# A change to a kernel

A Trainium2 kernel in raw Bass. Each change is traced through the code before it is run; then its result is given, and at the end why.

## The inputs

From the reference program:

~~~python
kernel_name = 'mk_dlrm_tower_d1_rec_r8_7f5029'
~~~

The reference program's inputs, by name, type and shape:

~~~text
dense_ctx: float32 [512, 16]
ids: int32 [512, 39]
tbl_0: float32 [125000, 32]
tbl_1: float32 [1000, 32]
tbl_2: float32 [1250, 32]
tbl_3: float32 [1000, 32]
tbl_4: float32 [1250, 32]
tbl_5: float32 [1250, 32]
tbl_6: float32 [12500, 32]
tbl_7: float32 [1250, 32]
tbl_8: float32 [1250, 32]
tbl_9: float32 [125000, 32]
tbl_10: float32 [1250, 32]
tbl_11: float32 [12500, 32]
tbl_12: float32 [1250, 32]
tbl_13: float32 [12500, 32]
tbl_14: float32 [12500, 32]
tbl_15: float32 [125000, 32]
tbl_16: float32 [1250, 32]
tbl_17: float32 [1000, 32]
tbl_18: float32 [125000, 32]
tbl_19: float32 [125000, 32]
tbl_20: float32 [1250, 32]
tbl_21: float32 [1250, 32]
tbl_22: float32 [12500, 32]
tbl_23: float32 [1250, 32]
tbl_24: float32 [1000, 32]
tbl_25: float32 [12500, 32]
tbl_26: float32 [1000, 32]
tbl_27: float32 [12500, 32]
tbl_28: float32 [1000, 32]
tbl_29: float32 [125000, 32]
tbl_30: float32 [1000, 32]
tbl_31: float32 [12500, 32]
tbl_32: float32 [1250, 32]
tbl_33: float32 [1250, 32]
tbl_34: float32 [1000, 32]
tbl_35: float32 [1250, 32]
tbl_36: float32 [12500, 32]
tbl_37: float32 [12500, 32]
tbl_38: float32 [1000, 32]
W_top1: float32 [757, 512]
b_top1: float32 [512]
W_top2: float32 [512, 256]
b_top2: float32 [256]
W_top3: float32 [256, 1]
L0_rec_w: float32 [32, 741, 32]
~~~

## The kernel

This version passes the check below.

~~~python
import concourse.bass as bass
from concourse import mybir
from contextlib import ExitStack
F = 39
D = 32
B = 512
P = 128
BT = B // P
Q = P // D
NBLK = (F + Q - 1) // Q
ROWS = [125000, 1000, 1250, 1000, 1250, 1250, 12500, 1250, 1250, 125000, 1250, 12500, 1250, 12500, 12500, 125000, 1250,
        1000, 125000, 125000, 1250, 1250, 12500, 1250, 1000, 12500, 1000, 12500, 1000, 125000, 1000, 12500, 1250, 1250,
        1000, 1250, 12500, 12500, 1000]
KH = 125
ORDER = sorted(range(F), key=lambda f: ROWS[f])[:Q]
ORDER += [f for f in range(F) if f not in ORDER]
J = max(ROWS[f] for f in ORDER[:Q]) // KH
NPAIR = F * (F - 1) // 2
DENSE = 16
H1, H2 = 512, 256
def pair_index(i, j):
    return i * F - i * (i + 1) // 2 + (j - i - 1)
def plan():
    chunks = []
    for f in range(F):
        n = f // Q
        cross = [(m, [(f, tuple(range(Q)))]) for m in range(n)]
        for m in range(0, n - 1, 2):
            chunks.append((f, cross[m:m + 2]))
        if n % 2:
            if f % 2:
                chunks.append((f, [(n - 1, [(f - 1, tuple(range(Q)))]), cross[n - 1]]))
            elif f == F - 1:
                chunks.append((f, [cross[n - 1], (n, [(Q * n + 1, (0,)), (Q * n + 2, (1,)), (Q * n, (2,))])]))
        if f % Q == Q - 1:
            a = Q * n
            chunks.append((f, [(n, [(a + 1, (0, 2, 3))]), (n, [(a + 2, (0,)), (a, (3,)), (a + 3, (2,))])]))
    return chunks
CHUNKS = plan()
TILES = [t for _, tiles in CHUNKS for t in tiles]
PARTS = [(m, f, qs) for m, parts in TILES for f, qs in parts]
NT, NW = len(TILES), len(PARTS)
FIRST_TILE = [sum(len(t) for _, t in CHUNKS[:k]) for k in range(len(CHUNKS) + 1)]
FIRST_PART = [sum(len(p) for _, t in CHUNKS[:k] for _, p in t) for k in range(len(CHUNKS) + 1)]
PIECE = 15
NPIECE = (NW + PIECE - 1) // PIECE
WC = PIECE * P // Q
ROWS_T = P // Q
KT = (NT + ROWS_T - 1) // ROWS_T
NBATCH = (NT + Q - 1) // Q
TBUF, WRING, EHL, NAT = 3, 3, 3, 3
PRODS = 5
NFIRST = 21
FLUSH = (2, 4, 5)
def z_row(t, q):
    return t // ROWS_T, D * (t % Q) + Q * ((t % ROWS_T) // Q) + q
def batch_of(t):
    return t // Q
def last_chunk_of(batch):
    last = min(Q * batch + Q, NT) - 1
    return next(k for k in range(len(CHUNKS)) if FIRST_TILE[k + 1] > last)
def steps():
    out = [("table",), ("onehot", 0), ("table low",), ("onehot", 1)]
    for j in range(J):
        if j + 2 < J:
            out.append(("onehot", j + 2))
        out.append(("slice", j))
        if j == 0:
            out.append(("consts",))
    out += [("weights", 0), ("picked",), ("weights", 1), ("hot low",)]
    piece = 2
    layer1 = [(done, (use, m)) for use, done in enumerate(FLUSH) for m in range(H1 // P)]
    next_layer1 = 0
    first_use = [next((k for k, c in enumerate(CHUNKS) if any(g == f for _, p in c[1] for g, _ in p)), len(CHUNKS))
                 for f in range(F)]
    need = [min(first_use[f:]) for f in range(F)]
    split, stack = Q, 0
    def stacked():
        nonlocal stack
        out.append(("feature", stack))
        stack += 1
        if stack > Q and (stack % Q == 0 or stack == F):
            out.append(("block", (stack - 1) // Q))
    for k in range(len(CHUNKS)):
        while split < F and need[split] <= k + AHEAD_SPLIT:
            if split - stack >= EHL - 1:
                stacked()
            else:
                out.append(("split", split))
                split += 1
        while stack < F and need[stack] <= k + AHEAD_STACK:
            stacked()
        if piece < NPIECE and k % W_CHUNKS == 0:
            out.append(("weights", piece))
            piece += 1
        out.append(("chunk", k))
        if layer1 and k >= max(last_chunk_of(layer1[0][0] * ROWS_T // Q - 1) + 5, next_layer1):
            out.append(("layer1", *layer1.pop(0)[1]))
            next_layer1 = k + LAYER1_GAP
    for _, unit in layer1:
        out.append(("layer1", *unit))
    return out
LAYER1_GAP = 3
TOP_AT = 30
W_CHUNKS = 2
WBUF = 2
AHEAD_SPLIT = 5
AHEAD_STACK = 3
STEPS = steps()
SPARE = [s for s in STEPS if s[0] in ("feature", "block", "layer1")]
USE = {s: n for n, s in enumerate(SPARE)}
EARLY = sum(s in USE for s in STEPS[:STEPS.index(("chunk", 0))])
def bank_of(n):
    return 0 if n >= EARLY else n % (1 + 2 * TBUF)
def use_before(n):
    return max((m for m in range(n) if bank_of(m) == bank_of(n)), default=None)
def tower(nc, dense_t, ids_t, tables, hot_ids, hot_rows, pick_c, w_dense, w1_z, w1_dense, b1_t, w2_t, b2_t, w3_t, ident_c, select_c, out):
    fp32 = mybir.dt.float32
    fp32r = mybir.dt.float32r
    bf16 = mybir.dt.bfloat16
    fp16 = mybir.dt.float16
    int32 = mybir.dt.int32
    ALU = mybir.AluOpType
    ACT = mybir.ActivationFunctionType
    w_split = nc.dram_tensor("w_split", (NPIECE, 2, P, WC), fp32, kind="Internal").ap()
    ctx = ExitStack()
    with ctx:
        def sb(name, shape, dt=fp32):
            return ctx.enter_context(nc.sbuf_tensor(name, shape, dt))
        def sem(name):
            return ctx.enter_context(nc.semaphore(name))
        ids = sb("ids_sb", [P, (F - Q) * BT], mybir.dt.int32)
        e_nat = sb("e_nat", [P, NAT, BT, Q, D])
        e_parts = sb("e_parts", [P, EHL, BT, 2, 2, D], fp32r)
        e_stack_first = sb("e_stack_first", [P, NFIRST, B], fp32r)
        e_blk = sb("e_blk", [P, NBLK, B])
        w_raw = sb("w_raw", [P, WBUF, WC])
        w_parts = sb("w_parts", [P, WBUF, 2, WC], fp32r)
        w_ring = sb("w_ring", [P, WRING, PIECE, P], fp32r)
        prod = sb("prod", [P, PRODS, 2, B])
        z = sb("z", [P, KT, B])
        w1 = sb("w1", [P, KT, H1])
        w1d = sb("w1d", [DENSE, H1])
        dense = sb("dense", [DENSE, B])
        w2 = sb("w2", [P, H1 // P, H2])
        w3 = sb("w3", [P, H2 // P])
        b1 = sb("b1", [P, H1 // P])
        b2 = sb("b2", [P, H2 // P])
        h1 = sb("h1", [P, H1 // P, B])
        h2 = prod[:, 0]
        y = prod[0:1, 1, 0, :]
        ident = sb("ident", [P, P])
        select = sb("select", [P, 2 * D - Q])
        ident_r = sb("ident_r", [P, P], fp32r)
        with ExitStack() as early:
            def early_sb(name, shape, dt):
                return early.enter_context(nc.sbuf_tensor(name, shape, dt))
            table = early_sb("table", [KH, Q, J, D], fp32)
            table_parts = early_sb("table_parts", [KH, 3, Q, J, D], bf16)
            hot_ids_16 = early_sb("hot_ids_16", [KH, Q * B], fp16)
            row_of = early_sb("row_of", [KH, J], fp32)
            pick_in = early_sb("pick_in", [P, 2, P], fp32)
            pick = early_sb("pick", [P, 2, P], fp32r)
            e_high_t = early_sb("e_high_t", [P, B], fp32r)
            e_low_t = early_sb("e_low_t", [P, B], fp32r)
        e_stack_late = sb("e_stack_late", [P, F - NFIRST, B], fp32r)
        hot_ids_in = h1[0:KH].rearrange("p a b -> p (a b)").bitcast(int32)
        onehot = z[0:KH].rearrange("p a b -> p (a b)").bitcast(bf16).rearrange("p (a b) -> p a b", a=KT // 2)
        def e_stack(f):
            return e_stack_first[:, f, :] if f < NFIRST else e_stack_late[:, f - NFIRST, :]
        t_ps = [ctx.enter_context(nc.psum_tensor(f"t_ps{i}", [P, 2, B], fp32)) for i in range(TBUF)]
        z_ps = ctx.enter_context(nc.psum_tensor("z_ps", [P, B], fp32))
        spare = ctx.enter_context(nc.psum_tensor("spare", [P, B], fp32))
        h1_ps = [t_ps[m // 2][:, m % 2, :] for m in range(H1 // P)]
        h2_ps = [t_ps[2][:, m, :] for m in range(H2 // P)]
        y_ps = z_ps[0:1, :]
        ids_in = sem("ids_in")
        row_of_in = sem("row_of_in")
        consts_in = sem("consts_in")
        top_in = sem("top_in")
        table_in = sem("table_in")
        hot_ids_arrived = sem("hot_ids_arrived")
        pick_ready = sem("pick_ready")
        table_high = sem("table_high")
        table_rest = sem("table_rest")
        table_mid = sem("table_mid")
        table_low = sem("table_low")
        hot_ids_ready = sem("hot_ids_ready")
        onehot_ready = sem("onehot_ready")
        onehot_used = sem("onehot_used")
        picked_out = sem("picked_out")
        hot_high = sem("hot_high")
        hot_low = sem("hot_low")
        gathered = [sem(f"gathered{f}") for f in range(F)]
        pad_zeroed = sem("pad_zeroed")
        e_high = sem("e_high")
        e_low = sem("e_low")
        spare_filled = sem("spare_filled")
        spare_out = sem("spare_out")
        w_raw_in = [sem(f"w_raw_in{i}") for i in range(WBUF)]
        w_high = sem("w_high")
        w_low = sem("w_low")
        w_saved = [sem(f"w_saved{i}") for i in range(WBUF)]
        w_loaded = [sem(f"w_loaded{i}") for i in range(WRING)]
        t_ready = sem("t_ready")
        prod_ready = sem("prod_ready")
        summed = sem("summed")
        z_out = sem("z_out")
        h1_sum = sem("h1_sum")
        h1_added = sem("h1_added")
        h1_ready = sem("h1_ready")
        h2_sum = sem("h2_sum")
        h2_ready = sem("h2_ready")
        y_sum = sem("y_sum")
        y_ready = sem("y_ready")
        y_stored = sem("y_stored")
        def bank(step):
            at = bank_of(USE[step]) - 1
            return spare[:] if at < 0 else t_ps[at // 2][:, at % 2, :]
        def rows_twice(f):
            rows = e_nat[:, f // Q % NAT, :, f % Q, :]
            return bass.AP(rows.tensor, rows.offset, [rows.ap[0], rows.ap[1], [0, 2], rows.ap[2]])
        block = ctx.enter_context(nc.Block())
        @block.gpsimd
        def _(pool):
            nc.gpsimd.memset(e_blk[P - D:P, NBLK - 1, :], 0.0).then_inc(pad_zeroed, 1)
            pool.wait_ge(ids_in, 16)
            def gather(f):
                if f % Q == 0 and f // Q > NAT:
                    pool.wait_ge(spare_filled, USE["block", f // Q - NAT] + 1)
                for bt in range(BT):
                    at = (f - Q) * BT + bt
                    pool.indirect_dma_start(
                        out=e_nat[:, f // Q % NAT, bt, f % Q, :], out_offset=None, in_=tables[ORDER[f]],
                        in_offset=bass.IndirectOffsetOnAxis(ap=ids[:, at:at + 1], axis=0),
                    ).then_inc(gathered[f], 16)
            for f in range(Q, F):
                gather(f)
        @block.sync
        def _(sp):
            def raw(i):
                sp.dma_start(w_raw[:, i % WBUF, :], w_dense[i]).then_inc(w_raw_in[i % WBUF], 16)
            def load(i):
                sp.wait_ge(w_saved[i % WBUF], 16 * (i // WBUF + 1))
                if i >= WRING:
                    last = PIECE * (i - WRING + 1)
                    sp.wait_ge(t_ready, next(k for k in range(len(CHUNKS)) if FIRST_PART[k + 1] >= last) + 1)
                for s in range(2):
                    piece = w_split[i, s]
                    twice = bass.AP(piece.tensor, piece.offset, [[0, 2], [Q * WC, D], [1, Q * WC]])
                    sp.dma_start(w_ring[2 * D * s:2 * D * (s + 1), i % WRING].bitcast(fp32).rearrange("p a b -> p (a b)"),
                                 twice).then_inc(w_loaded[i % WRING], 16)
            sp.dma_start(ids[:], ids_t).then_inc(ids_in, 16)
            for q in range(Q):
                sp.dma_start(table[:, q], tables[ORDER[q]].rearrange("(p j) x -> p j x", p=KH)).then_inc(table_in, 16)
            every = bass.AP(hot_ids.tensor, hot_ids.offset, [[0, KH], [1, Q * B]])
            sp.dma_start(hot_ids_in, every).then_inc(hot_ids_arrived, 16)
            sp.dma_start(row_of[:], hot_rows).then_inc(row_of_in, 16)
            sp.dma_start(pick_in[:], pick_c).then_inc(consts_in, 16)
            sp.dma_start(ident[:], ident_c).then_inc(consts_in, 16)
            sp.dma_start(select[:], select_c).then_inc(consts_in, 16)
            raw(0)
            raw(1)
            loaded = 0
            for step in STEPS:
                if step[0] == "weights":
                    i = step[1]
                    sp.wait_ge(w_high, i + 1)
                    sp.wait_ge(w_low, i + 1)
                    sp.dma_start(w_split[i].rearrange("s p x -> p s x"),
                                 w_parts[:, i % WBUF].bitcast(fp32)).then_inc(w_saved[i % WBUF], 16)
                    if i + WBUF < NPIECE:
                        raw(i + WBUF)
                    if loaded < min(i, WRING):
                        load(loaded)
                        loaded += 1
                elif step[0] == "chunk":
                    if WRING <= loaded < NPIECE and FIRST_PART[step[1]] >= PIECE * (loaded - WRING + 1):
                        load(loaded)
                        loaded += 1
                    if step[1] == TOP_AT:
                        sp.wait_ge(hot_ids_ready, 1)
                        for tile, source in ((w1, w1_z), (w1d, w1_dense), (dense, dense_t), (w2, w2_t), (w3, w3_t),
                                             (b1, b1_t), (b2, b2_t)):
                            sp.dma_start(tile[:], source).then_inc(top_in, 16)
            sp.wait_ge(y_ready, 1)
            sp.dma_start(out.rearrange("b o -> o b"), y).then_inc(y_stored, 16)
            sp.wait_ge(y_stored, 16)
        @block.scalar
        def _(act):
            z_taken = 0
            top_waited = False
            def take_z():
                nonlocal z_taken
                last = min(ROWS_T // Q * (z_taken + 1), NBATCH)
                act.wait_ge(summed, last)
                nc.scalar.copy(z[:, z_taken, :], z_ps[:]).then_inc(z_out, 1)
                z_taken += 1
            for step in STEPS:
                if step[0] == "weights":
                    i = step[1]
                    act.wait_ge(w_raw_in[i % WBUF], 16 * (i // WBUF + 1))
                    if i >= WBUF:
                        act.wait_ge(w_saved[i % WBUF], 16 * (i // WBUF))
                    nc.scalar.copy(w_parts[:, i % WBUF, 0, :], w_raw[:, i % WBUF, :]).then_inc(w_high, 1)
                elif step[0] == "split":
                    f = step[1]
                    act.wait_ge(gathered[f], 16 * BT)
                    if f - Q >= EHL:
                        act.wait_ge(spare_filled, USE["feature", f - EHL] + 1)
                    nc.scalar.copy(e_parts[:, f % EHL, :, :, 0, :], rows_twice(f)).then_inc(e_high, 1)
                elif step[0] == "feature":
                    f = step[1]
                    act.wait_ge(spare_filled, USE[step] + 1)
                    nc.scalar.copy(e_stack(f), bank(step)).then_inc(spare_out, 1)
                elif step[0] == "table":
                    act.wait_ge(table_in, 16 * Q)
                    nc.scalar.copy(table_parts[:, 0], table[:]).then_inc(table_high, 1)
                    act.wait_ge(table_rest, 1)
                    nc.scalar.copy(table_parts[:, 1], table[:]).then_inc(table_mid, 1)
                elif step[0] == "picked":
                    act.wait_ge(onehot_used, J)
                    nc.scalar.copy(e_blk[:, 0, :], z_ps[:]).then_inc(picked_out, 1)
                    nc.scalar.copy(e_high_t[:], z_ps[:]).then_inc(hot_high, 1)
                elif step[0] == "block":
                    n = step[1]
                    rows = min(F - Q * n, Q) * D
                    act.wait_ge(spare_filled, USE[step] + 1)
                    nc.scalar.copy(e_blk[0:rows, n, :], bank(step)[0:rows, :]).then_inc(spare_out, 1)
                elif step[0] == "layer1" and step[1] == 0:
                    m = step[2]
                    if not top_waited:
                        act.wait_ge(top_in, 16 * 7)
                        top_waited = True
                    act.wait_ge(spare_filled, USE[step] + 1)
                    nc.scalar.activation(h1[:, m, :], spare[:], ACT.Identity, bias=b1[:, m:m + 1]).then_inc(spare_out, 1)
                elif step[0] == "chunk":
                    if z_taken < KT - 1 and step[1] >= last_chunk_of(ROWS_T // Q * (z_taken + 1) - 1) + 3:
                        take_z()
            while z_taken < KT:
                take_z()
            for m in range(H1 // P):
                act.wait_ge(h1_added, m + 1)
                nc.scalar.activation(h1[:, m, :], h1[:, m, :], ACT.Relu).then_inc(h1_ready, 1)
            for m in range(H2 // P):
                act.wait_ge(h2_sum, m + 1)
                nc.scalar.activation(h2[:, m, :], h2_ps[m], ACT.Relu, bias=b2[:, m:m + 1]).then_inc(h2_ready, 1)
            act.wait_ge(y_sum, 1)
            nc.scalar.copy(y, y_ps).then_inc(y_ready, 1)
        @block.vector
        def _(dve):
            dve.wait_ge(pad_zeroed, 1)
            seen = set()
            for step in STEPS:
                if step[0] == "table":
                    dve.wait_ge(table_high, 1)
                    nc.vector.tensor_tensor(table[:], table[:], table_parts[:, 0], ALU.subtract).then_inc(table_rest, 1)
                    dve.wait_ge(hot_ids_arrived, 16)
                    nc.vector.tensor_copy(hot_ids_16[:], hot_ids_in).then_inc(hot_ids_ready, 1)
                    dve.wait_ge(row_of_in, 16)
                elif step[0] == "onehot":
                    j = step[1]
                    dve.wait_ge(hot_ids_ready, 1)
                    if j >= KT // 2:
                        dve.wait_ge(onehot_used, j - KT // 2 + 1)
                    nc.vector.tensor_scalar(onehot[:, j % (KT // 2), :], hot_ids_16[:], row_of[:, j:j + 1], None,
                                            ALU.is_equal).then_inc(onehot_ready, 1)
                elif step[0] == "table low":
                    dve.wait_ge(table_mid, 1)
                    nc.vector.tensor_tensor(table_parts[:, 2], table[:], table_parts[:, 1],
                                            ALU.subtract).then_inc(table_low, 1)
                elif step[0] == "consts":
                    dve.wait_ge(consts_in, 16 * 3)
                    nc.vector.tensor_copy(ident_r[:], ident[:])
                    nc.vector.tensor_copy(pick[:], pick_in[:]).then_inc(pick_ready, 1)
                elif step[0] == "hot low":
                    dve.wait_ge(hot_high, 1)
                    nc.vector.tensor_tensor(e_low_t[:], e_blk[:, 0, :], e_high_t[:].bitcast(fp32),
                                            ALU.subtract).then_inc(hot_low, 1)
                elif step[0] == "weights":
                    i = step[1]
                    dve.wait_ge(w_high, i + 1)
                    nc.vector.tensor_tensor(w_parts[:, i % WBUF, 1, :], w_raw[:, i % WBUF, :],
                                            w_parts[:, i % WBUF, 0, :].bitcast(fp32), ALU.subtract).then_inc(w_low, 1)
                elif step[0] == "split":
                    f = step[1]
                    dve.wait_ge(e_high, f - Q + 1)
                    nc.vector.tensor_tensor(e_parts[:, f % EHL, :, :, 1, :], rows_twice(f),
                                            e_parts[:, f % EHL, :, :, 0, :].bitcast(fp32), ALU.subtract).then_inc(e_low, 1)
                elif step[0] == "chunk":
                    k = step[1]
                    tiles = CHUNKS[k][1]
                    first, n = tiles[0][0], len(tiles)
                    by = e_blk[:, first:first + 2, :]
                    if tiles[-1][0] == first:
                        by = e_blk[:, first:first + 1, :].to_broadcast([P, n, B])
                    dve.wait_ge(t_ready, k + 1)
                    for m in sorted({m for m, _ in tiles} - seen):
                        if m == 0:
                            dve.wait_ge(picked_out, 1)
                        else:
                            dve.wait_ge(spare_out, USE["block", m] + 1)
                        seen.add(m)
                    if k >= PRODS:
                        dve.wait_ge(summed, batch_of(FIRST_TILE[k - PRODS + 1] - 1) + 1)
                    nc.vector.tensor_tensor(prod[:, k % PRODS, 0:n, :], t_ps[k % TBUF][:, 0:n, :], by,
                                            ALU.mult).then_inc(prod_ready, 1)
                elif step[0] == "layer1" and step[1] > 0:
                    m = step[2]
                    dve.wait_ge(spare_filled, USE[step] + 1)
                    nc.vector.tensor_tensor(h1[:, m, :], spare[:], h1[:, m, :], ALU.add).then_inc(spare_out, 1)
            for m in range(H1 // P):
                dve.wait_ge(h1_sum, m + 1)
                nc.vector.tensor_tensor(h1[:, m, :], h1_ps[m], h1[:, m, :], ALU.add).then_inc(h1_added, 1)
        @block.tensor
        def _(pe):
            batches = 0
            def sums(upto):
                nonlocal batches
                while batches < NBATCH and last_chunk_of(batches) < upto:
                    b = batches
                    pe.wait_ge(prod_ready, last_chunk_of(b) + 1)
                    per = ROWS_T // Q
                    if b == 0:
                        pe.wait_ge(hot_high, 1)
                    elif b % per == 0:
                        pe.wait_ge(z_out, b // per)
                    for t in range(Q * b, min(Q * b + Q, NT)):
                        k = next(k for k in range(len(CHUNKS)) if FIRST_TILE[k + 1] > t)
                        g, at = t % Q, Q * (b % per)
                        last = nc.tensor.matmul(z_ps[D * g:D * (g + 1), :], select[:, D - Q - at:2 * D - Q - at],
                                                prod[:, k % PRODS, t - FIRST_TILE[k], :],
                                                start=(b % per == 0), stop=(b % per == per - 1 or t + Q >= NT))
                    last.then_inc(summed, 1)
                    batches += 1
            def spare_free(step):
                if use_before(USE[step]) is not None:
                    pe.wait_ge(spare_out, use_before(USE[step]) + 1)
            stacks = 0
            top_waited = False
            for step in STEPS:
                if step[0] == "slice":
                    j = step[1]
                    if j == 0:
                        pe.wait_ge(table_low, 1)
                    pe.wait_ge(onehot_ready, j + 1)
                    for i in range(3):
                        for q in range(Q):
                            last = nc.tensor.matmul(z_ps[D * q:D * (q + 1), :], table_parts[:, i, q, j, :],
                                                    onehot[:, j % (KT // 2), q * B:(q + 1) * B],
                                                    start=(j == 0 and i == 0), stop=(j == J - 1 and i == 2))
                    last.then_inc(onehot_used, 1)
                elif step[0] == "feature" and step[1] < Q:
                    f = step[1]
                    if f == 0:
                        pe.wait_ge(pick_ready, 1)
                        pe.wait_ge(hot_low, 1)
                    spare_free(step)
                    rows = slice(D * (f % Q), D * (f % Q + 1))
                    nc.tensor.matmul(bank(step), pick[rows, 0, :], e_high_t[rows, :], start=True, stop=False)
                    nc.tensor.matmul(bank(step), pick[rows, 1, :], e_low_t[rows, :], start=False,
                                     stop=True).then_inc(spare_filled, 1)
                elif step[0] == "feature":
                    f = step[1]
                    pe.wait_ge(e_low, f - Q + 1)
                    spare_free(step)
                    for bt in range(BT):
                        parts = e_parts[:, f % EHL, bt].rearrange("p r s x -> p (r s x)")
                        last = nc.tensor.matmul(bank(step)[:, bt * P:(bt + 1) * P], parts, ident_r[:], start=True, stop=True)
                    last.then_inc(spare_filled, 1)
                elif step[0] == "block":
                    n = step[1]
                    fs = min(F - Q * n, Q)
                    spare_free(step)
                    for bt in range(BT):
                        last = nc.tensor.transpose(bank(step)[0:fs * D, bt * P:(bt + 1) * P],
                                                   e_nat[:, n % NAT, bt, 0:fs, :].rearrange("p f x -> p (f x)"), ident[:])
                    last.then_inc(spare_filled, 1)
                elif step[0] == "layer1":
                    use, m = step[1:]
                    cols = slice(m * P, (m + 1) * P)
                    if not top_waited:
                        pe.wait_ge(top_in, 16 * 7)
                        top_waited = True
                    spare_free(step)
                    pe.wait_ge(z_out, FLUSH[use])
                    kts = range(FLUSH[use - 1] if use else 0, FLUSH[use])
                    if use == 0:
                        nc.tensor.matmul(spare[:], w1d[:, cols], dense[:], start=True, stop=False)
                    for kt in kts:
                        last = nc.tensor.matmul(spare[:], w1[:, kt, cols], z[:, kt, :],
                                                start=(use > 0 and kt == kts[0]), stop=(kt == kts[-1]))
                    last.then_inc(spare_filled, 1)
                elif step[0] == "chunk":
                    k = step[1]
                    sums(k - TBUF + 1)
                    if k >= TBUF:
                        pe.wait_ge(prod_ready, k - TBUF + 1)
                    else:
                        uses = [n for n in range(EARLY) if bank_of(n) in (1 + 2 * k, 2 + 2 * k)]
                        if uses:
                            pe.wait_ge(spare_out, uses[-1] + 1)
                    part = FIRST_PART[k]
                    for n, (m, parts) in enumerate(CHUNKS[k][1]):
                        for at, (f, qs) in enumerate(parts):
                            i = part // PIECE
                            if part % PIECE == 0:
                                pe.wait_ge(w_loaded[i % WRING], 32 * (i // WRING + 1))
                            if USE["feature", f] + 1 > stacks:
                                stacks = USE["feature", f] + 1
                                pe.wait_ge(spare_out, stacks)
                            last = nc.tensor.matmul(t_ps[k % TBUF][:, n, :], w_ring[:, i % WRING, part % PIECE, :],
                                                    e_stack(f), start=(at == 0), stop=(at == len(parts) - 1))
                            part += 1
                    last.then_inc(t_ready, 1)
            sums(len(CHUNKS))
            pe.wait_ge(z_out, KT)
            for m in range(H1 // P):
                for kt in range(FLUSH[-1], KT):
                    last = nc.tensor.matmul(h1_ps[m], w1[:, kt, m * P:(m + 1) * P], z[:, kt, :],
                                            start=(kt == FLUSH[-1]), stop=(kt == KT - 1))
                last.then_inc(h1_sum, 1)
            for kt in range(H1 // P):
                pe.wait_ge(h1_ready, kt + 1)
                for m in range(H2 // P):
                    last = nc.tensor.matmul(h2_ps[m], w2[:, kt, m * P:(m + 1) * P], h1[:, kt, :],
                                            start=(kt == 0), stop=(kt == H1 // P - 1))
                    if kt == H1 // P - 1:
                        last.then_inc(h2_sum, 1)
            for m in range(H2 // P):
                pe.wait_ge(h2_ready, m + 1)
                last = nc.tensor.matmul(y_ps, w3[:, m:m + 1], h2[:, m, :], start=(m == 0), stop=(m == H2 // P - 1))
            last.then_inc(y_sum, 1)
def lay_out(inputs):
    import numpy as np
    def array(name):
        return np.ascontiguousarray(inputs[name])
    arrays = {f"tbl_{f}": array(f"tbl_{f}") for f in range(F)}
    ids = array("ids")[:, ORDER]
    arrays["hot_ids"] = np.ascontiguousarray(ids.T[:Q].reshape(1, Q * B))
    arrays["ids"] = np.ascontiguousarray(ids.reshape(BT, P, F).transpose(1, 2, 0)[:, Q:].reshape(P, -1))
    arrays["dense"] = np.ascontiguousarray(array("dense_ctx").T)
    w = array("L0_rec_w")
    parts = np.zeros((D, NPIECE * PIECE, Q, D), w.dtype)
    for n, (m, f, qs) in enumerate(PARTS):
        for q in qs:
            a, b = ORDER[f], ORDER[Q * m + q]
            parts[:, n, q, :] = w[:, pair_index(b, a), :] if b < a else w[:, pair_index(a, b), :].T
    arrays["w"] = np.ascontiguousarray(parts.reshape(D, NPIECE, Q * WC).transpose(1, 0, 2).reshape(NPIECE, P, WC))
    w1 = array("W_top1")
    w1_z = np.zeros((P, KT, H1), w1.dtype)
    for t, (m, parts_) in enumerate(TILES):
        kt = z_row(t, 0)[0]
        for f, qs in parts_:
            for q in qs:
                a, b = ORDER[f], ORDER[Q * m + q]
                w1_z[z_row(t, q)[1], kt] = w1[pair_index(min(a, b), max(a, b))]
    arrays["w1_z"] = w1_z
    arrays["w1_dense"] = np.ascontiguousarray(w1[NPAIR:])
    arrays["b1"] = np.ascontiguousarray(array("b_top1").reshape(H1 // P, P).T)
    arrays["w2"] = np.ascontiguousarray(array("W_top2").reshape(H1 // P, P, H2).transpose(1, 0, 2))
    arrays["b2"] = np.ascontiguousarray(array("b_top2").reshape(H2 // P, P).T)
    arrays["w3"] = np.ascontiguousarray(array("W_top3").reshape(H2 // P, P).T)
    arrays["ident"] = np.eye(P, dtype=np.float32)
    select = np.zeros((P, 2 * D - Q), np.float32)
    for q in range(Q):
        select[D * q:D * (q + 1), D - Q + q] = 1.0
    arrays["select"] = select
    arrays["hot_rows"] = np.arange(KH * J, dtype=np.float32).reshape(KH, J)
    pick = np.zeros((Q, D, 2, 2, 2, D), np.float32)
    for s in range(2):
        for x in range(D):
            pick[:, x, s, :, s, x] = 1.0
    arrays["pick"] = pick.reshape(P, 2, P)
    return arrays
def kernel(**inputs):
    import concourse.bacc as _bacc
    from concourse import mybir as _mybir
    from concourse.bass_utils import run_bass_kernel_spmd as _run
    nc = _bacc.Bacc("TRN2", target_bir_lowering=False, num_devices=1)
    arrays = {f"in_{name}": a for name, a in lay_out(inputs).items()}
    aps = {name: nc.dram_tensor(name, a.shape, _mybir.dt.from_np(a.dtype), kind="ExternalInput").ap()
           for name, a in arrays.items()}
    out = nc.dram_tensor("out_y", (B, 1), _mybir.dt.float32, kind="ExternalOutput").ap()
    tower(nc, aps["in_dense"], aps["in_ids"], [aps[f"in_tbl_{f}"] for f in range(F)],
          aps["in_hot_ids"], aps["in_hot_rows"], aps["in_pick"], aps["in_w"], aps["in_w1_z"],
          aps["in_w1_dense"], aps["in_b1"], aps["in_w2"], aps["in_b2"], aps["in_w3"], aps["in_ident"],
          aps["in_select"], out)
    r = _run(nc, [arrays], core_ids=[0])
    return r.results[0]["out_y"]
~~~

## The check

Each version is built for the chip and then run in the instruction-level simulator with its race detector on. The run must end, and the outputs must be finite and agree with the reference within bounds. A version can fail by a data race, a semaphore race, a deadlock, NaN or inf, wrong values, a read of memory that it has not written, or a refusal by the build. The simulator fills memory that was never written with NaN and refuses most reads of bytes that still belong to an earlier tile.

## Change 1, to the kernel above

~~~diff
--- before.py
+++ after.py
@@ -51,7 +51,7 @@
 TBUF, WRING, EHL, NAT = 3, 3, 3, 3
 PRODS = 5
 NFIRST = 21
-FLUSH = (2, 4, 5)
+FLUSH = (1, 3, 5)
 def z_row(t, q):
     return t // ROWS_T, D * (t % Q) + Q * ((t % ROWS_T) // Q) + q
 def batch_of(t):
~~~

### Trace

1. The diff has one hunk: `FLUSH = (2, 4, 5)` becomes `FLUSH = (1, 3, 5)`. It alters where `steps()` places the `layer1` steps, the `z_out` counts and `kts` ranges in PE's `layer1` branch, and so the `USE` order on `spare`. `FLUSH[-1]` stays 5, so the tail range is unchanged. No buffer, shape or semaphore is added.

2. Sizes. For blocks n = 0..8 the cross tiles number 4n each, 144 in all; n = 9 gives 27; self tiles are 2 for each of nine blocks plus 1. NT = 144 + 27 + 18 + 1 = 190. KT = ceil(190/32) = 6, NBATCH = 48. Every chunk holds two tiles: n = 0 gives 1 chunk, n = 1 gives 3, n = 2 gives 5, n = 3 gives 7, and the rest follow suit, for 95 chunks. So chunk k holds tiles 2k and 2k+1.

3. Does the K coverage of layer 1 stay whole? Use 0 takes kt 0, use 1 takes `range(1, 3)`, use 2 takes `range(3, 5)`, and the tail takes kt 5. All six are covered once, and each group has a start and a stop (use 0 starts on `w1d`). The sum is intact.

4. Is z ready for use 0? PE does `pe.wait_ge(z_out, FLUSH[use])`, now 1. Act's `take_z` for kt 0 is placed at chunk `last_chunk_of(7) + 3` = 15 + 3 = 18 and waits `summed` 8. PE issues batch 7 when `15 < k - 2`, at chunk 18. Both precede any `layer1` step whose threshold is 15 + 5 = 20, so this wait can be met.

5. Placement of the first `layer1`. The condition is `k >= max(last_chunk_of(FLUSH*8 - 1) + 5, next_layer1)`. With 2 it was 31 + 5 = 36. With 1 it is 15 + 5 = 20. Thus ("layer1", 0, 0) follows ("chunk", 20), and with `LAYER1_GAP = 3` units m = 1, 2, 3 follow chunks 23, 26 and 29.

6. Who supplies w1, w1d, dense and b1? Sync issues these loads only under `if step[1] == TOP_AT:`, at ("chunk", 30), each with `.then_inc(top_in, 16)`. PE's first `layer1` does `pe.wait_ge(top_in, 16 * 7)`, and act's does `act.wait_ge(top_in, 16 * 7)`. No other line increments `top_in`. Previously 36 lay after 30; now 20 lies before it. Question: can sync run ahead to chunk 30 while PE and act stand at chunk 20?

7. Sync between chunks 20 and 30. Parts: 190 plus 2 extra for each of nine self chunks and 2 for the final one gives NW = 210, so NPIECE = 14. Pieces 0 and 1 are placed early; `piece < NPIECE and k % W_CHUNKS == 0` puts piece 2 at k = 0, piece 12 at k = 20, piece 13 at k = 22. ("weights", 12) comes before chunk 20, hence before the `layer1` step. ("weights", 13) comes before chunk 22, after it.

8. Sync at ("weights", 13) does `sp.wait_ge(w_high, 14)`. The 14th increment comes from act's `nc.scalar.copy(w_parts[:, i % WBUF, 0, :], ...)` for i = 13. Act walks the same STEPS in order and stands earlier, at ("layer1", 0, 0), on `top_in` 112. `top_in` is 0 until sync gets to chunk 30, which is after ("weights", 13). The cycle closes: sync waits on act's `w_high`, act waits on sync's `top_in`. The Trainium skill describes each engine as having its own instruction stream, synchronised only through semaphores, so a blocked wait holds what follows in that stream.

9. Does DVE or PE offer a way out? PE also stands on `top_in` before chunk 21; DVE then stalls on `t_ready` 22 at chunk 21. Neither increments `w_high` or `top_in`. Could sync's waits in `load` matter instead? They wait on `t_ready` of earlier chunks and only add delay.

10. Could something fail sooner? Before chunk 20 the steps are those of the passing schedule, because only `layer1` placement depends on FLUSH and its units now begin after chunk 20. `EARLY` counts uses before chunk 0 and does not change. The aliasing of `hot_ids_in` with `h1` is not reached, since the first `h1` write follows the unmet wait.

11. Forecast: the arithmetic of layer 1 stays correct, but act and PE wait for the top weights at chunk 20 while sync cannot pass the piece 13 wait to load them. This holds on every schedule, so the run should stop in a deadlock.

Verdict before the run: it deadlocks (chance of passing: 2 in 100).

### Result

The version deadlocked.

~~~text
DeadlockException: Deadlock detected!
simulate(): machine quiescent with 5 timeline(s) still parked — deadlock:
  Core 0: SP waits for ACT, ACT waits for SP.
  Core 0: SP is stuck at I-567 (EventSemaphore, just before kernel.py:270): w_high (Sem163) is 13 and must be >= 14. ACT I-766 (TensorCopy, kernel.py:305) would add 1, but comes 6 instructions after I-757, where ACT is stuck.
  Core 0: ACT is stuck at I-757 (EventSemaphore, just before kernel.py:336): top_in (Sem103) is 0 and must be >= 112. SP I-574 (DMACopy, kernel.py:285) would add 16, but comes 5 instructions after I-567, where SP is stuck; 6 more instructions would add to it.
  Core 0: PE is stuck at I-1714 (EventSemaphore, just before kernel.py:489): top_in (Sem103) is 0 and must be >= 112. SP I-574 (DMACopy, kernel.py:285) would add 16, but comes 5 instructions after I-567, where SP is stuck; 6 more instructions would add to it.
  Core 0: DVE is stuck at I-1053 (EventSemaphore, just before kernel.py:406): t_ready (Sem170) is 21 and must be >= 22. PE I-1719 (Matmult, kernel.py:512) would add 1, but comes 4 instructions after I-1714, where PE is stuck; 73 more instructions would add to it.
  Core 0: PL is stuck at I-396 (RegisterMove, just before kernel.py:233): spare_filled (Sem159) is 24 and must be >= 32. PE I-1716 (Matmult, kernel.py:491) would add 1, but comes 2 instructions after I-1714, where PE is stuck; 35 more instructions would add to it.
~~~

## Trying a fix

Steps 6 to 8 already found this fault: SP I-567 needs w_high 14 (it is 13) while ACT I-757 needs top_in 112 (it is 0). TOP_AT must put the seven loads at or before chunk 20; 14 keeps the former lead of six chunks.

~~~diff
--- before.py
+++ after.py
@@ -102,5 +102,5 @@
     return out
 LAYER1_GAP = 3
-TOP_AT = 30
+TOP_AT = 14
 W_CHUNKS = 2
 WBUF = 2
~~~

SP now issues the seven top loads at chunk 14, before ("weights", 13), and its earlier waits need only steps that ACT, DVE and PE reach before chunk 20. The tiles loaded are neither aliased nor in the early region, so earlier writes should disturb nothing. The new risk is the earlier order on spare: uses now start after chunks 20, 52 and 84, yet each still waits for its predecessor and z_out is taken two chunks before. A hidden second fault seems unlikely. Chance of passing: 93 in 100.

The patched version passed the check.

The patched run met no deadlock, race or wrong value. It does not show that nothing stood behind the first cycle: the wait in `load(6)`, described below, did, and the patch moves the loads ahead of that wait too. The patched version was not run on a chip. The patch cures the fault and keeps the whole change. It gives up the later slot of the seven loads on the sync queue. "TOP_AT must put the seven loads at or before chunk 20" is too strict: SP could also issue them at chunk 21, before ("weights", 13) (not run). Raising the `+ 5` in the `layer1` threshold to 15 would put the first unit after chunk 30, but it would also move every unit later and so take back part of the change (not run).

## Why change 1 failed

The deciding rule comes from the code: the `layer1` wait must not come so early in STEPS that SP needs later steps of the waiting engines to get to `TOP_AT`. Before the change, the first threshold `last_chunk_of(15) + 5` = 31 + 5 = 36 lay beyond the loads, and nothing else kept that order.

A chip would likely hang too (not run): the waits are in the program, and the Trainium skill's architecture page has engines synchronise only through semaphores.

The trace in hindsight. The forecast was right, by the real cause; steps 5 to 8 decided it.

Step 9 is false where it says the waits in `load` "only add delay". FIRST_PART[25] = 50 + 10 = 60, so SP calls `load(6)` at ("chunk", 25) and waits for `t_ready` 25. PE stops at 21, so this wait would also hold SP before chunk 30, closing a second cycle through PE even without the piece 13 wait (not run). In the patched version SP issues the loads ahead of both waits.

The counts 190, 95, 210 and 14 recount correctly.

To carry over. When a constant moves a consumer step in a shared step list, compare its new place with the step at which the loading queue issues its data, and check every wait that queue meets between the two against engines already parked on that data.
